# A change to a kernel

A Trainium2 kernel in raw Bass. Each change is traced through the code before it is run; then its result is given, and at the end why.

## The kernel

This version passes the check below. Parts that the changes do not touch are left out, as marked.

~~~python
from contextlib import ExitStack
import concourse.bass as bass
from concourse import mybir
F32 = mybir.dt.float32
F32R = mybir.dt.float32r
F16 = mybir.dt.float16
I32 = mybir.dt.int32
I16 = mybir.dt.int16
ALU = mybir.AluOpType
ACT = mybir.ActivationFunctionType
AX = mybir.AxisListType
P = 128
EPS = 1e-5
def wait_count(eng, sem, n):
# ... lines 15 to 23 stand in the diff
    NC = B * TC
    KC = C // P
    HC = H // P
    GT = 4
    NG = NC // GT
    GB = TC // GT
# ... lines 30 to 34 left out
    ST = NU * HC
    BITS, RB = 15, 3
    KT = 2 ** RB - 1
    ROUNDS = BITS // RB
    HB = B // 2
# ... lines 40 to 45 stand in the diff
    x_v = x.rearrange("b (p c) d -> b p c d", c=TC)
    out_v = out.rearrange("b (p c) d -> p b c d", c=TC)
    xn_v = xn_dram.rearrange("(b p c) d -> p b c d", b=B, c=TC)
    out_rows = out.rearrange("b t d -> (b t) d")
    with ExitStack() as stack:
        def sb(name, shape, dt):
            return stack.enter_context(nc.sbuf_tensor(name, shape, dt))
        def sem(name):
            return stack.enter_context(nc.semaphore(name))
        bank = [stack.enter_context(nc.psum_tensor(f"bank{i}", [P, 512], F32)) for i in range(4)]
        wide = stack.enter_context(nc.psum_tensor("wide", [P, 4, 512], F32))
# ... lines 57 to 59 left out
        before = sb("before", [P, P], F16)
        ones_row = sb("ones_row", [1, P], F32)
        slot_no = sb("slot_no", [P, P, TC], F16)
        tok_no = sb("tok_no", [P, B, E, TC], F16)
        warm = sb("warm", [P, 1], F32)
        go_on = sb("go_on", [P, HB, E, TC], F16)
        row0 = sb("row0", [P, B * LB], F32)
        neghalf = sb("neghalf", [P, NC], F32)
# ... lines 68 to 108 stand in the diff
        nb2 = sb("nb2", [P, NC], F32)
        gmax = sb("gmax", [P, NC], F32)
        gsum = sb("gsum", [P, NC], F32)
        prob = sb("prob", [P, B, TC, E], F32)
        upper = sb("upper", [P, B, TC, E], I32)
        lower = sb("lower", [P, B, TC, E], I32)
        key = sb("key", [P, B, TC, E], I16)
        above_found = sb("above_found", [P, B, TC, E], F32)
# ... lines 117 to 120 left out
        over = sb("over", [P, B, TC, KT * E], F16)
        reached = sb("reached", [P, B, KT + 1, E], I16)
        mask = [sb(f"mask{h}", [P, 2, HB, E, TC], F16) for h in range(2)]
        upto = [sb(f"upto{h}", [P, 2, HB, E, TC], F16) for h in range(2)]
        place = [sb(f"place{h}", [P, 2, HB, E, TC], F16) for h in range(2)]
        slot_any = sb("slot_any", [P, B, E, TC], F16)
        second = sb("second", [P, B, E, TC], F16)
        slot_of = sb("slot_of", [P, B, E, TC], F16)
        tok_val = sb("tok_val", [P, B, E, LB, TC], F16)
# ... lines 130 to 137 stand in the diff
        w2lo = sb("w2lo", [P, HC, C], F32R)
        xg = [sb(f"xg{g}", [P, NL, CX], F32) for g in range(NU)]
        pcol = [sb(f"pcol{g}", [P, NL], F32) for g in range(NU)]
        xhi = [sb(f"xhi{g}", [P, KC, UT], F32R) for g in range(NU)]
        xlo = [sb(f"xlo{g}", [P, KC, UT], F32R) for g in range(NU)]
        hraw = [sb(f"hraw{i}", [P, UT], F32) for i in range(2)]
        hhi = [sb(f"hhi{i}", [P, UT], F32R) for i in range(4)]
        hlo = [sb(f"hlo{i}", [P, UT], F32R) for i in range(4)]
# ... lines 146 to 159 stand in the diff
        qk_ready = sem("qk_ready")
        qk_bias_ready = sem("qk_bias_ready")
        wvT_ready = sem("wvT_ready")
# ... lines 163 to 174 stand in the diff
        exp_done = sem("exp_done")
        prb_turned = sem("prb_turned")
        prbT_ready = sem("prbT_ready")
        attended = sem("attended")
        rinv_ready = sem("rinv_ready")
        extra_ready = sem("extra_ready")
        x1_ready = sem("x1_ready")
# ... lines 182 to 184 left out
        nb2_ready = sem("nb2_ready")
# ... lines 186 to 209 left out
        raw_loaded = sem("raw_loaded")
# ... lines 211 to 226 left out
        dve_passed = sem("dve_passed")
        pe_passed = sem("pe_passed")
        pool_passed = sem("pool_passed")
# ... lines 230 to 249 stand in the diff
            return ap[:, h * HB:(h + 1) * HB]
        def columns_of(ap, g):
            return ap[:, bass.ts(g, GT)]
        def xcols(g):
            return x_all[:].rearrange("p b c d -> p (b c) d")[:, bass.ts(g, GT), 0:C]
        def extra_cols(g):
            return x_all[:].rearrange("p b c d -> p (b c) d")[:, bass.ts(g, GT), C:CX]
        def run_experts(eng, body):
            with eng.Fori(0, E - 1) as e:
                body(e, False)
            body(E - 1, True)
        block = stack.enter_context(nc.Block())
# ... lines 262 to 284 stand in the diff
                    sp.dma_start(out_g[:, g // GB, g % GB], xcols(g)).then_inc(rows_stored, 16)
# ... lines 286 to 292 stand in the diff
            def load_next(e, last):
                if not last:
                    sp.wait_ge(w2_split, HC * (e + 1))
                    sp.dma_start(w1raw[:], w1_v[:, e + 1]).then_inc(raw_loaded, 16)
                    sp.dma_start(w2raw[:], w2_v[:, e + 1]).then_inc(raw_loaded, 16)
            w1_v = w1.rearrange("e (k p) h -> p e k h", p=P)
            w2_v = w2.rearrange("e (k p) d -> p e k d", p=P)
            run_experts(sp, load_next)
        @block.gpsimd
        def _(pool):
            pool.memset(identf[:], 0.0).then_inc(bits_set, 1)
            pool.memset(before[:], 1.0).then_inc(bits_set, 1)
            pool.memset(ones_row[:], 1.0).then_inc(consts, 1)
# ... lines 306 to 311 stand in the diff
                               pattern=[[-1, P]], channel_multiplier=1).then_inc(consts, 1)
            pool.affine_select(out=before[:], in_=before[:], compare_op=ALU.is_gt, fill=0.0, base=0,
                               pattern=[[1, P]], channel_multiplier=-1).then_inc(consts, 1)
            pool.memset(onesb[:], 1.0).then_inc(consts, 1)
            pool.memset(floor_[:], 0).then_inc(consts, 1)
            pool.memset(go_on[:, :, :, 0:1], 0.0).then_inc(consts, 1)
            pool.iota(step_wide[:], [[0, ROUNDS], [1, KT + 1], [0, E]], base=0, channel_multiplier=0).then_inc(consts, 1)
            pool.iota(slot_no[:], [[1, P], [0, TC]], base=1, channel_multiplier=0,
                      allow_small_or_imprecise_dtypes=True).then_inc(consts, 1)
            pool.iota(tok_no[:], [[0, B * E], [1, TC]], base=0, channel_multiplier=TC,
                      allow_small_or_imprecise_dtypes=True).then_inc(consts, 1)
            pool.iota(row0[:], [[T, B], [0, LB]], base=0, channel_multiplier=0,
                      allow_small_or_imprecise_dtypes=True).then_inc(consts, 1)
            pool.wait_ge(consts, N_CONST)
# ... lines 326 to 335 stand in the diff
            def factors(lo, hi, n):
                pool.wait_ge(ve2_ready, n)
                pool.tensor_tensor(rs2[:, lo:hi], ve2[:, lo:hi], neghalf[:, lo:hi], ALU.pow).then_inc(rstd2, 1)
            run_steps(pool, step, {NG + 1: lambda: factors(0, NC - 3 * GT, 1),
                                   NG + 2: lambda: factors(NC - 3 * GT, NC - GT, 2)})
            factors(NC - GT, NC, 3)
# ... lines 342 to 347 left out
            def scatter(g, e):
                for i in range(NL):
# ... lines 350 to 352 left out
                    pool.indirect_dma_start(out=out_rows, out_offset=at, in_=ysb[g][:, i, :], in_offset=None,
                                            compute_op=ALU.add).then_inc(rows_added, 16)
# ... lines 355 to 371 left out
                pool.sem_inc(settled, 1)
            pool.wait_ge(rows_stored, 16 * NG)
            pool.sem_inc(settled, 1)
# ... lines 375 to 428 stand in the diff
            act.wait_ge(rows_stored, 16 * NG)
            act.wait_ge(nb2_ready, 1)
            def normalise(g):
                m, rs = columns_of(nb2, g), columns_of(rs2, g)
                for i in range(GT):
                    a = act.activation(xcols(g)[:, i, :], xcols(g)[:, i, :], ACT.Identity, bias=m[:, i:i + 1],
                                       scale=rs[:, i:i + 1])
# ... lines 436 to 439 left out
            act.activation(x_all[:, :, :, C:C + E].rearrange("p b c e -> p (b c) e"),
                           prob[:].rearrange("p b c e -> p (b c) e"), ACT.Copy).then_inc(xn2_ready, 1)
# ... lines 442 to 444 left out
            def w1_part(j, n):
                act.activation(w1hi[:, j], w1raw[:, :, bass.ts(j, P)], ACT.Copy).then_inc(w1_hi, 1)
            def w2_part(j, n):
                act.activation(w2hi[:, j], w2raw[:, j], ACT.Copy).then_inc(w2_hi, 1)
            act.wait_ge(raw_loaded, 32)
# ... lines 450 to 453 left out
            def x_part(g, k, n, src=2):
                act.wait_ge(xg_turned, n)
                act.activation(xhi[g][:, k], bank[src][:], ACT.Copy).then_inc(x_hi, 1)
            def gelu(s, n):
# ... lines 458 to 460 left out
                act.activation(hraw[s % 2][:], bank[s % 2][:], ACT.Gelu).then_inc(gelu_done, 1)
            def y_rows(g, e):
# ... lines 463 to 465 left out
                for i in range(NL):
                    if i % 2 == 0:
                        act.wait_ge(bank_done, (NL // 2) * (NU * e + g) + i // 2 + 1)
                    act.activation(ysb[g][:, i, :], bank[4 + 2 * g + i // 2][:, (i % 2) * C:(i % 2 + 1) * C],
                                       ACT.Copy, scale=pcol[g][:, i:i + 1]).then_inc(y_ready, 1)
# ... lines 471 to 474 left out
            def expert(e, last):
                for s in range(ST):
# ... lines 477 to 483 left out
                    if s == HC - 1 and not last:
                        act.wait_ge(raw_loaded, 32 * (e + 2))
                    if HC - 1 <= s < 2 * HC - 1 and not last:
                        j = s - (HC - 1)
                        act.wait_ge(ff1_done, ST * e + HC + j + 1)
                        w1_part(j, 0)
                    if s > HC and not last:
                        j = s - HC - 1
                        act.wait_ge(ff2_done, (HC - 1) * (NU * e + 1) + j + 1)
# ... lines 493 to 495 left out
                    if s % HC == HC - 1:
                        y_rows(s // HC, e)
            run_experts(act, expert)
        @block.tensor
# ... lines 500 to 531 stand in the diff
                                      start=(k == 0), stop=(k == KC - 1))
                t.then_inc(folded, 1)
                for k in range(KC):
                    t = pe.matmul(wide[:, 1, 0:B * S], bq_sb[:, k:k + 1].to_broadcast([P, P]), kT[:, k, :],
# ... lines 536 to 541 stand in the diff
                                  qk[:, k, 0, S:SX], start=(k == 0), stop=(k == KC - 1))
                for k in range(KC):
                    t = pe.matmul(wide[0:1, 2, 64:64 + EX], bv_col[:, k:k + 1], qk[:, k, 0, S:SX],
# ... lines 545 to 557 stand in the diff
                    turn(dst[:, 0:P], identf[:])
# ... lines 559 to 606 stand in the diff
                        pe.wait_ge(over_ready[h][b], r + 1)
                        for c in range(TC):
                            t = pe.matmul(counts(h)[:, b, E:], onesb[:], over[:, h * HB + b, c, :],
                                          start=(c == 0), stop=(c == TC - 1))
                    t.then_inc(counted[h], 1)
            def rank_bases(h):
                pe.wait_ge(summed[h], 2)
                sums = upto[h][:].rearrange("p m b e c -> p (m b e) c")[:, :, TC - 1]
# ... lines 615 to 631 left out
            def ff1(s, n, e):
# ... lines 633 to 635 left out
                if g == 0:
                    pe.wait_ge(w1_split, HC * e + j + 1)
# ... lines 638 to 647 left out
            def ff2(s, n, e):
                g, j = s // HC, s % HC
                if g == 0:
                    pe.wait_ge(w2_split, HC * e + j + 1)
# ... lines 652 to 689 left out
                    if 1 <= s <= B and not last:
                        list_batch(s - 1, e + 1)
                    ff2(s, ST * e + s, e)
# ... lines 693 to 760 stand in the diff
                    keep_wait(dve, dve_passed)
# ... lines 762 to 780 stand in the diff
            dve.wait_ge(rstd2, 3)
            dve.tensor_tensor(logits[:], x_all[:, :, :, C:C + E].rearrange("p b c e -> p (b c) e"),
                              rs2[:].unsqueeze(2).to_broadcast([P, NC, E]), ALU.mult).then_inc(soft, 1)
            dve.wait_ge(soft, 1)
# ... lines 785 to 791 stand in the diff
            dve.reciprocal(gmax[:], gsum[:]).then_inc(soft, 1)
            dve.wait_ge(soft, 5)
            dve.tensor_tensor(pr, pr, gmax[:].unsqueeze(2).to_broadcast([P, NC, E]), ALU.mult).then_inc(soft, 1)
            def flat(ap):
                return ap.rearrange("p b c e -> p (b c e)")
            def try_bits(h, r, n):
                full = [P, HB, KT + 1, E]
                dve.tensor_tensor(half(cand, h), half(floor_, h).unsqueeze(2).to_broadcast(full),
                                  step_bits[:, bass.ds(r, 1)].to_broadcast(full), ALU.bitwise_or).then_inc(cand_ready[h], 1)
            def compare(h, b, n):
                dve.wait_ge(cand_ready[h], n + 1)
                dve.tensor_tensor(
                    half(over, h)[:, b].rearrange("p c (k e) -> p c k e", k=KT),
                    half(key, h)[:, b].unsqueeze(2).to_broadcast([P, TC, KT, E]),
                    half(cand, h)[:, b, 1:].unsqueeze(1).to_broadcast([P, TC, KT, E]), ALU.is_ge).then_inc(over_ready[h][b], 1)
            def keep_reached(h, n):
                dve.wait_ge(counted[h], n + 1)
                dve.scalar_tensor_tensor(out=half(reached, h).rearrange("p b k e -> p b (k e)"), in0=counts(h),
                                         scalar=float(CAP), in1=half(cand, h).rearrange("p b k e -> p b (k e)"),
                                         op0=ALU.is_ge, op1=ALU.mult).then_inc(reached_ready[h], 1)
# ... lines 812 to 870 left out
            dve.scalar_tensor_tensor(out=flat(above_found[:]), in0=flat(above_found[:]), scalar=float(2 ** BITS),
                                     in1=flat(lower[:]), op0=ALU.mult, op1=ALU.add).then_inc(key_parts, 1)
# ... lines 873 to 878 left out
            def place_chosen(h):
# ... lines 880 to 890 left out
                for m in range(2):
                    dve.wait_ge(masks[h], m + 1)
                    dve.tensor_tensor_scan(flat(upto[h][:, m]), flat(go_on[:]), flat(mask[h][:, m]), 0.0, ALU.mult,
                                           ALU.add).then_inc(summed[h], 1)
                dve.wait_ge(summed[h], 2)
                dve.wait_ge(ranked[h], 1)
                dve.tensor_tensor(place[h][:].rearrange("p m b e c -> p (m b e) c"),
                                  upto[h][:].rearrange("p m b e c -> p (m b e) c"),
                                  bank[2 + 2 * h][:, 0:2 * HB * E].unsqueeze(2).to_broadcast([P, 2 * HB * E, TC]),
                                  ALU.add).then_inc(placed[h], 1)
                dve.wait_ge(placed[h], 1)
                dve.tensor_tensor(place[h][:].rearrange("p m b e c -> p (m b e c)"),
                                  place[h][:].rearrange("p m b e c -> p (m b e c)"),
                                  mask[h][:].rearrange("p m b e c -> p (m b e c)"), ALU.mult).then_inc(placed[h], 1)
                dve.wait_ge(placed[h], 2)
                dve.tensor_tensor(flat(half(slot_any, h)), flat(place[h][:, 0]), flat(place[h][:, 1]),
                                  ALU.add).then_inc(placed[h], 1)
# ... lines 908 to 911 left out
                dve.scalar_tensor_tensor(out=flat(half(slot_of, h)), in0=flat(half(second, h)), scalar=-float(P),
                                         in1=flat(half(slot_any, h)), op0=ALU.mult, op1=ALU.add).then_inc(placed[h], 1)
                tv = half(tok_val, h).rearrange("p b e l c -> p (b e) l c")
                tn = half(tok_no, h).rearrange("p b e c -> p (b e) c")
                dve.tensor_tensor(tv[:, :, 1, :], half(second, h).rearrange("p b e c -> p (b e) c"), tn,
                                  ALU.mult).then_inc(placed[h], 1)
                dve.wait_ge(placed[h], 6)
                dve.tensor_tensor(tv[:, :, 0, :], tn, tv[:, :, 1, :], ALU.subtract).then_inc(placed[h], 1)
# ... lines 920 to 923 left out
            def index_list(g, e, src=3):
                dve.wait_ge(listed[g], UB * (e + 1))
                dve.tensor_tensor(gidx[:, g * NL:(g + 1) * NL], bank[src][:, g * NL:(g + 1) * NL],
                                  row0[:, g * NL:(g + 1) * NL], ALU.add).then_inc(gidx_ready[g], 1)
            def x_rest_part(g, k, n, src=2):
                dve.wait_ge(x_hi, n)
                dve.tensor_tensor(xlo[g][:, k], bank[src][:], xhi[g][:, k].bitcast(F32), ALU.subtract).then_inc(x_split, 1)
            def prob_column(g, e):
                dve.tensor_copy(pcol[g][:].unsqueeze(2), xg[g][:, :, C:C + E][:, :, bass.ds(e, 1)]).then_inc(pcol_ready, 1)
            def split_h(s, n):
# ... lines 934 to 936 left out
                dve.tensor_tensor(hlo[s % 4][:], hraw[s % 2][:], hhi[s % 4][:].bitcast(F32),
                                  ALU.subtract).then_inc(h_split, 1)
            def w1_rest(j, n):
                dve.wait_ge(w1_hi, n + 1)
                dve.tensor_tensor(w1lo[:, j], w1raw[:, :, bass.ts(j, P)], w1hi[:, j].bitcast(F32),
                                  ALU.subtract).then_inc(w1_split, 1)
            def w2_rest(j, n):
                dve.wait_ge(w2_hi, n + 1)
                dve.tensor_tensor(w2lo[:, j], w2raw[:, j], w2hi[:, j].bitcast(F32),
                                  ALU.subtract).then_inc(w2_split, 1)
# ... lines 947 to 965 left out
            def expert(e, last):
                for s in range(ST):
# ... lines 968 to 990 left out
                    if HC - 1 <= s < 2 * HC - 1 and not last:
                        j = s - (HC - 1)
                        w1_rest(j, HC * (e + 1) + j)
                    if s > HC and not last:
                        j = s - HC - 1
                        w2_rest(j, HC * (e + 1) + j)
# ... lines 997 to 1004 stand in the diff
    from concourse import mybir as _mybir
# ... lines 1006 to 1013 stand in the diff
    build(nc, *args)
    r = _run(nc, [arrays], core_ids=[0])
    return r.results[0]["out_0_dram"]
~~~

## The check

Each version is built for the chip and then run in the instruction-level simulator with its race detector on. The run must end, and the outputs must be finite and agree with the reference within bounds. A version can fail by a data race, a semaphore race, a deadlock, NaN or inf, wrong values, a read of memory that it has not written, or a refusal by the build. The simulator fills memory that was never written with NaN and refuses most reads of bytes that still belong to an earlier tile.

## Change 1, to the kernel above

~~~diff
--- before.py
+++ after.py
@@ -15,9 +15,9 @@
     if isinstance(n, int) and n <= 0:
         return
     eng.wait_ge(sem, n)
-def build(nc, x, ctx_in, Wq, bq, Wk, bk, Wv, bv, gate_w, w1, w2, out):
+def build(nc, x, xT, ctxT_in, Wq, WkT, Wv, WvT, bv, small, w1, w2, out):
     B, T, C = x.shape
-    S = ctx_in.shape[1]
+    S = ctxT_in.shape[1] // B
     E, _, H = w1.shape
     CAP = 2 * T // E
     TC = T // P
@@ -40,6 +40,8 @@
     EX = E + 1
     SX = S + EX
     CX = C + EX
+    VX = CX + 1
+    GP = GT * P
     assert UB == HB and NU == 2
     assert KC == 2 and UT == 512 and B * S == 2 * P and NC * E == 256
     xn_dram = nc.dram_tensor("xn_rows", (B * T, CX), F32, kind="Internal").ap()
@@ -68,41 +70,39 @@
         inv_c = sb("inv_c", [P, P], F32)
         step_wide = sb("step_wide", [P, ROUNDS, KT + 1, E], I32)
         step_bits = sb("step_bits", [P, ROUNDS, KT + 1, E], I16)
-        wk_sb = sb("wk_sb", [P, KC, C], F32)
         wq_sb = sb("wq_sb", [P, KC, C], F32)
         wv_sb = sb("wv_sb", [P, KC, C], F32)
-        ctx_sb = sb("ctx_sb", [P, KC, C], F32)
-        bk_sb = sb("bk_sb", [P, KC], F32)
-        bq_sb = sb("bq_sb", [P, KC], F32)
-        bv_ext = sb("bv_ext", [1, CX], F32)
-        bv_col = sb("bv_col", [P, KC], F32)
-        gate_sb = sb("gate_sb", [P, KC, E], F32)
+        wq_mean = sb("wq_mean", [P, KC], F32)
+        small_sb = sb("small_sb", [P, KC * (3 + E)], F32)
+        bk_sb, bq_sb, bv_col = (small_sb[:, i * KC:(i + 1) * KC] for i in range(3))
+        gate_sb = small_sb[:, 3 * KC:].rearrange("p (k e) -> p k e", k=KC)
+        bv_ext = sb("bv_ext", [1, VX], F32)
         ctxT = sb("ctxT", [P, KC, B * S], F32)
         wkT = sb("wkT", [P, KC, C], F32)
-        wvT = sb("wvT", [P, KC, CX], F32)
+        wvT = sb("wvT", [P, KC, VX], F32)
         kT = sb("kT", [P, KC, B * S], F32)
         qk = sb("qk", [P, KC, B, SX], F32)
         qk_bias = sb("qk_bias", [P, B, S], F32)
-        v_sb = sb("v_sb", [S, B, CX], F32)
-        v_odd = sb("v_odd", [P, B // 2, CX], F32)
+        v_sb = sb("v_sb", [S, B, VX], F32)
+        v_odd = sb("v_odd", [P, B // 2, VX], F32)
         x_all = sb("x_all", [P, B, TC, CX], F32)
         st1 = sb("st1", [P, GT, 6], F32)
         mv1 = sb("mv1", [P, GT, 2], F32)
         ve1 = sb("ve1", [P, NC], F32)
+        raw = sb("raw", [P, 4, KC, GP], F32)
+        w1raw = raw[:, 0:2].rearrange("p a k n -> p (a k n)").rearrange("p (k h) -> p k h", k=KC)
+        w2raw = raw[:, 2:4].rearrange("p a k n -> p (a k n)").rearrange("p (j d) -> p j d", j=HC)
+        assert KC * H == 2 * KC * GP and HC * C == 2 * KC * GP
         rs1 = sb("rs1", [P, NC], F32)
-        nm1 = sb("nm1", [P, NC], F32)
         ysb = [sb(f"ysb{g}", [P, NL, C], F32) for g in range(NU)]
         assert NL == GT
-        xc, sq = ysb
-        xcT = sb("xcT", [P, KC, GT * P], F32)
-        score = sb("score", [P, GT, S], F32)
-        nmax = sb("nmax", [P, GT], F32)
-        prb = sb("prb", [P, GT, S], F32)
-        psums = sb("psums", [P, GT], F32)
+        sq = ysb[0]
+        score = [sb(f"score{i}", [P, GT, S], F32) for i in range(2)]
+        nmax = [sb(f"nmax{i}", [P, GT], F32) for i in range(2)]
+        prb = [sb(f"prb{i}", [P, GT, S], F32) for i in range(2)]
         prbT = sb("prbT", [S, GT * P], F32)
         rinv = sb("rinv", [P, GT], F32)
         logits = sb("logits", [P, NC, E], F32)
-        nm2 = sb("nm2", [P, NC], F32)
         ss2 = sb("ss2", [P, NC], F32)
         ve2 = sb("ve2", [P, NC], F32)
         rs2 = sb("rs2", [P, NC], F32)
@@ -130,8 +130,6 @@
         onehot = sb("onehot", [P, B, P, TC], F16)
         gidx = sb("gidx", [P, B * LB], I32)
         sidx = sb("sidx", [P, B * LB], I32)
-        w1raw = sb("w1raw", [P, KC, H], F32)
-        w2raw = sb("w2raw", [P, HC, C], F32)
         w1hi = sb("w1hi", [P, HC, KC, P], F32R)
         w1lo = sb("w1lo", [P, HC, KC, P], F32R)
         w2hi = sb("w2hi", [P, HC, C], F32R)
@@ -146,14 +144,14 @@
         kv_loaded = sem("kv_loaded")
         q_loaded = sem("q_loaded")
         v_loaded = sem("v_loaded")
-        x_first = sem("x_first")
-        x_second = sem("x_second")
-        x_rest = sem("x_rest")
+        small_loaded = sem("small_loaded")
+        x_loaded = [sem(f"x_loaded{g}") for g in range(NG)]
+        xT_loaded = [sem(f"xT_loaded{g}") for g in range(NG)]
+        wq_summed = sem("wq_summed")
+        wq_ready = sem("wq_ready")
         consts = sem("consts")
         bits_set = sem("bits_set")
         folded = sem("folded")
-        ctxT_ready = sem("ctxT_ready")
-        wkT_ready = sem("wkT_ready")
         kT0_ready = sem("kT0_ready")
         kT1_ready = sem("kT1_ready")
         gate_ready = sem("gate_ready")
@@ -163,12 +161,8 @@
         v_ready = sem("v_ready")
         v_moved = sem("v_moved")
         stats1 = sem("stats1")
-        mean1 = sem("mean1")
         var1 = sem("var1")
         rstd1 = sem("rstd1")
-        xc_ready = sem("xc_ready")
-        xc_turned = sem("xc_turned")
-        xcT_ready = sem("xcT_ready")
         scored = sem("scored")
         score_ready = sem("score_ready")
         max_ready = sem("max_ready")
@@ -230,20 +224,16 @@
         def keep_wait(eng, passed):
             eng.sem_inc(passed, 1)
         LAST = 4
-        N_CONST = 13
+        N_CONST = 15
         def active(j, stage):
-            return not isinstance(j, int) or 0 <= j - stage < NG
+            return 0 <= j - stage < NG
         def run_steps(eng, body, after={}):
-            for j in range(LAST + 1):
+            for j in range(NG + LAST):
                 body(j)
                 if j in after:
                     after[j]()
-            with eng.Fori(LAST + 1, NG) as j:
-                body(j)
-            for j in range(NG, NG + LAST):
-                body(j)
-                if j in after:
-                    after[j]()
+        def score_bank(g):
+            return bank[g % 2][:, 0:GT * SX].rearrange("p (i s) -> p i s", i=GT)
         def counts(h):
             return bank[h][:, 0:HB * (KT + 1) * E].rearrange("p (b n) -> p b n", b=HB)
         def half(ap, h):
@@ -262,23 +252,20 @@
         @block.sync
         def _(sp):
             x_g = x.rearrange("b (p q c) d -> p b q c d", q=GB, c=GT)
-            sp.dma_start(wk_sb[:], Wk.rearrange("(k p) d -> p k d", p=P)).then_inc(kv_loaded, 16)
-            sp.dma_start(ctx_sb[:], ctx_in.rearrange("b s d -> (b s) d").rearrange("(k p) d -> p k d", p=P)).then_inc(kv_loaded, 16)
-            sp.dma_start(bk_sb[:], bk.rearrange("(k p) -> p k", p=P), allow_slow_non_contiguous=True).then_inc(kv_loaded, 16)
-            sp.dma_start(xcols(0), x_g[:, 0, 0]).then_inc(x_first, 16)
+            xT_g = xT.rearrange("(k p) b n -> p k b n", p=P)
+            sp.dma_start(wkT[:], WkT.rearrange("(k p) d -> p k d", p=P)).then_inc(kv_loaded, 16)
             sp.dma_start(wq_sb[:], Wq.rearrange("(k p) d -> p k d", p=P)).then_inc(q_loaded, 16)
-            sp.dma_start(bq_sb[:], bq.rearrange("(k p) -> p k", p=P), allow_slow_non_contiguous=True).then_inc(q_loaded, 16)
-            sp.dma_start(gate_sb[:], gate_w.rearrange("(k p) e -> p k e", p=P)).then_inc(q_loaded, 16)
-            sp.dma_start(xcols(1), x_g[:, 0, 1]).then_inc(x_second, 16)
-            sp.dma_start(wv_sb[:], Wv.rearrange("(k p) d -> p k d", p=P)).then_inc(v_loaded, 16)
-            sp.dma_start(bv_ext[:, 0:C], bv.rearrange("(a d) -> a d", a=1)).then_inc(v_loaded, 16)
-            sp.dma_start(bv_col[:], bv.rearrange("(k p) -> p k", p=P), allow_slow_non_contiguous=True).then_inc(v_loaded, 16)
-            for b in range(1, B):
-                sp.dma_start(x_all[:, b, :, 0:C], x_v[b]).then_inc(x_rest, 16)
-            sp.dma_start(w1raw[:], w1[0].rearrange("(k p) h -> p k h", p=P)).then_inc(raw_loaded, 16)
-            sp.dma_start(w2raw[:], w2[0].rearrange("(k p) d -> p k d", p=P)).then_inc(raw_loaded, 16)
+            def load_turned(g):
+                sp.dma_start(raw[:, g % 4], xT_g[:, :, g // GB, g % GB * GP:(g % GB + 1) * GP]).then_inc(xT_loaded[g], 16)
+            for g in range(NG):
+                if g < 4:
+                    load_turned(g)
+                sp.dma_start(xcols(g), x_g[:, g // GB, g % GB]).then_inc(x_loaded[g], 16)
             out_g = out.rearrange("b (p q c) d -> p b q c d", q=GB, c=GT)
             def step(j):
+                if active(j, 1) and j - 1 + 4 < NG:
+                    sp.wait_ge(scored, j)
+                    load_turned(j - 1 + 4)
                 if active(j, 4):
                     g = j - 4
                     sp.wait_ge(x1_ready, GT * (g + 1))
@@ -286,7 +273,11 @@
             def odd_values():
                 sp.wait_ge(v_ready, 2)
                 sp.dma_start(v_sb[:, 1:B:2, :], v_odd[S:P]).then_inc(v_moved, 16)
-            run_steps(sp, step, {2: odd_values})
+            def first_weights():
+                sp.wait_ge(scored, NG)
+                sp.dma_start(w1raw[:], w1[0].rearrange("(k p) h -> p k h", p=P)).then_inc(raw_loaded, 16)
+                sp.dma_start(w2raw[:], w2[0].rearrange("(k p) d -> p k d", p=P)).then_inc(raw_loaded, 16)
+            run_steps(sp, step, {2: odd_values, NG + 1: first_weights})
             for b in range(B):
                 sp.wait_ge(xn2_ready, GB * (b + 1) + 1)
                 sp.dma_start(xn_v[:, b], x_all[:, b]).then_inc(xn_stored, 16)
@@ -306,6 +297,8 @@
             pool.memset(inv_c[:], 1.0 / C).then_inc(consts, 1)
             pool.memset(qk[:, :, :, SX - 1:SX], 1.0 / C).then_inc(consts, 1)
             pool.memset(neghalf[:], -0.5).then_inc(consts, 1)
+            pool.memset(wvT[:, :, CX:VX], 0.0).then_inc(consts, 1)
+            pool.memset(bv_ext[:, CX:VX], 1.0).then_inc(consts, 1)
             pool.memset(go_on[:], 1.0).then_inc(bits_set, 1)
             pool.wait_ge(bits_set, 3)
             pool.affine_select(out=identf[:], in_=identf[:], compare_op=ALU.not_equal, fill=1.0, base=0,
@@ -326,10 +319,6 @@
             def step(j):
                 if active(j, 0):
                     g = j
-                    wait_count(pool, xc_turned, KC * g)
-                    pool.wait_ge(mean1, g + 1)
-                    pool.tensor_tensor(xc[:], xcols(g), columns_of(nm1, g).unsqueeze(2).to_broadcast([P, GT, C]),
-                                       ALU.add).then_inc(xc_ready, 1)
                     pool.wait_ge(var1, g + 1)
                     pool.tensor_tensor(columns_of(rs1, g), columns_of(ve1, g), neghalf[:, 0:GT],
                                        ALU.pow).then_inc(rstd1, 1)
@@ -375,54 +364,52 @@
             run_experts(pool, expert)
         @block.scalar
         def _(act):
-            act.wait_ge(folded, 1)
-            act.activation(ctxT[:].rearrange("p k s -> p (k s)"), bank[0][:], ACT.Copy).then_inc(ctxT_ready, 1)
-            def setup():
-                act.wait_ge(kv_loaded, 48)
-                act.wait_ge(folded, 3)
+            act.dma_start(ctxT[:], ctxT_in.rearrange("(k p) s -> p k s", p=P)).then_inc(kv_loaded, 16)
+            act.dma_start(small_sb[:], small).then_inc(small_loaded, 16)
+            act.dma_start(wvT[:, :, 0:C], WvT.rearrange("(k p) d -> p k d", p=P)).then_inc(v_loaded, 16)
+            act.dma_start(wv_sb[:], Wv.rearrange("(k p) d -> p k d", p=P)).then_inc(v_loaded, 16)
+            act.dma_start(bv_ext[:, 0:C], bv.rearrange("(a d) -> a d", a=1)).then_inc(v_loaded, 16)
+            def keys():
+                act.wait_ge(small_loaded, 16)
+                act.wait_ge(folded, 1)
                 act.activation(kT[:, 0], bank[3][:, 0:256], ACT.Identity, bias=bk_sb[:, 0:1]).then_inc(kT0_ready, 1)
-                act.wait_ge(folded, 5)
-                act.activation(wvT[:, :, 0:C], bank[2][:].rearrange("p (k s) -> p k s", k=KC), ACT.Copy).then_inc(wvT_ready, 1)
             def folded_keys():
-                act.wait_ge(folded, 6)
+                act.wait_ge(folded, 4)
                 act.activation(qk[:, :, :, 0:S], wide[:, 0].rearrange("p (k b s) -> p k b s", k=KC, b=B),
                                ACT.Copy).then_inc(qk_ready, 1)
-                act.wait_ge(folded, 8)
+                act.wait_ge(folded, 6)
                 act.activation(wvT[:, :, C:CX], wide[:, 2, 16:16 + KC * EX].rearrange("p (k s) -> p k s", k=KC),
                                ACT.Copy).then_inc(wvT_ready, 1)
                 act.activation(bv_ext[:, C:CX], wide[0:1, 2, 64:64 + EX], ACT.Copy).then_inc(wvT_ready, 1)
             def values():
-                act.wait_ge(folded, 9)
+                act.wait_ge(folded, 7)
                 for b in range(2):
                     dst = v_sb[:, 0:B:2, :] if b == 0 else v_odd[S:P]
-                    act.activation(dst, wide[b * S:(b + 1) * S, 0:B // 2, 0:CX], ACT.Copy).then_inc(v_ready, 1)
+                    act.activation(dst, wide[b * S:(b + 1) * S, 0:B // 2, 0:VX], ACT.Copy).then_inc(v_ready, 1)
             def step(j):
                 if active(j, 3):
                     g = j - 3
                     act.wait_ge(prb_turned, g + 1)
                     act.activation(prbT[:], bank[3][0:S, :], ACT.Copy).then_inc(prbT_ready, 1)
-                if active(j, 1):
-                    g = j - 1
-                    for k in range(KC):
-                        act.wait_ge(xc_turned, KC * g + k + 1)
-                        act.activation(xcT[:, k], bank[k][:], ACT.Copy).then_inc(xcT_ready, 1)
                 if active(j, 4):
                     g = j - 4
                     wait_count(act, squared, GT * g)
-                    act.wait_ge(extra_ready, g + 1)
-                    m, ss = columns_of(nm2, g), columns_of(ss2, g)
+                    m, ss = extra_cols(g)[:, :, E:EX], columns_of(ss2, g)
                     for i in range(GT):
                         act.wait_ge(x1_ready, GT * g + i + 1)
-                        act.activation(sq[:, i, :], xcols(g)[:, i, :], ACT.Square, bias=m[:, i:i + 1],
+                        act.activation(sq[:, i, :], xcols(g)[:, i, :], ACT.Square, bias=m[:, i, :], scale=-1.0,
                                        accum_out=ss[:, i:i + 1]).then_inc(squared, 1)
                 if active(j, 2):
                     g = j - 2
+                    act.wait_ge(score_ready, g + 1)
+                    act.activation(extra_cols(g), score_bank(g)[:, :, S:SX], ACT.Copy).then_inc(extra_ready, 1)
                     act.wait_ge(max_ready, g + 1)
+                    wait_count(act, prb_turned, g - 1)
                     for i in range(GT):
-                        a = act.activation(prb[:, i, :], score[:, i, :], ACT.Exp, bias=nmax[:, i:i + 1],
-                                           accum_out=psums[:, i:i + 1])
+                        a = act.activation(prb[g % 2][:, i, :], score[g % 2][:, i, :], ACT.Exp, bias=nmax[g % 2][:, i:i + 1])
                     a.then_inc(exp_done, 1)
-            run_steps(act, step, {0: setup, 1: folded_keys, 2: values})
+            keys()
+            run_steps(act, step, {0: folded_keys, 1: values})
             act.wait_ge(soft, 3)
             pr = prob[:].rearrange("p b c e -> p (b c e)")
             act.activation(pr, pr, ACT.Exp).then_inc(gexp, 1)
@@ -500,32 +487,21 @@
         def _(pe):
             def turn(dst, src, ident=identf):
                 return pe.transpose(dst, src, ident[:])
-            pe.wait_ge(consts, N_CONST)
-            pe.wait_ge(kv_loaded, 48)
-            for dst, src in ((bank[0], ctx_sb), (bank[1], wk_sb)):
-                for k in range(KC):
-                    for r in range(2):
-                        t = turn(dst[:, k * 256 + r * P:k * 256 + (r + 1) * P], src[:, r, k * P:(k + 1) * P])
-                t.then_inc(folded, 1)
-            pe.wait_ge(ctxT_ready, 1)
-            pe.wait_ge(wkT_ready, 1)
+            pe.wait_ge(kv_loaded, 32)
             for m in range(KC):
                 for k in range(KC):
                     t = pe.matmul((bank[3][:, 0:256], wide[:, 3, 0:256])[m], wkT[:, k, m * P:(m + 1) * P], ctxT[:, k, :],
                                   start=(k == 0), stop=(k == KC - 1))
-            t.then_inc(folded, 1)
-            pe.wait_ge(q_loaded, 48)
+                t.then_inc(folded, 1)
+            pe.wait_ge(consts, N_CONST)
+            pe.wait_ge(small_loaded, 16)
             for k in range(KC):
                 t = pe.matmul(wide[:, 2, 0:E], inv_c[:], gate_sb[:, k, :], start=(k == 0), stop=(k == KC - 1))
-            t.then_inc(folded, 1)
-            pe.wait_ge(v_loaded, 48)
-            for k in range(KC):
-                for r in range(2):
-                    t = turn(bank[2][:, k * 256 + r * P:k * 256 + (r + 1) * P], wv_sb[:, r, k * P:(k + 1) * P])
             t.then_inc(folded, 1)
             def folded_keys():
                 pe.wait_ge(kT0_ready, 1)
                 pe.wait_ge(kT1_ready, 1)
+                pe.wait_ge(wq_ready, KC)
                 for m in range(KC):
                     for k in range(KC):
                         t = pe.matmul(wide[:, 0, m * 256:(m + 1) * 256], wq_sb[:, k, m * P:(m + 1) * P], kT[:, k, :],
@@ -536,6 +512,7 @@
                                   start=(k == 0), stop=(k == KC - 1))
                 t.then_inc(folded, 1)
                 pe.wait_ge(gate_ready, KC)
+                pe.wait_ge(v_loaded, 48)
                 for r in range(KC):
                     for k in range(KC):
                         pe.matmul(wide[:, 2, 16 + r * EX:16 + (r + 1) * EX], wv_sb[:, k, r * P:(r + 1) * P],
@@ -545,13 +522,13 @@
                                   start=(k == 0), stop=(k == KC - 1))
                 t.then_inc(folded, 1)
             def values():
-                pe.wait_ge(wvT_ready, 3)
+                pe.wait_ge(wvT_ready, 2)
                 pe.wait_ge(qk_ready, 1)
                 pe.wait_ge(qk_bias_ready, 1)
                 for q in range(B // 2):
                     for k in range(KC):
-                        pe.matmul(wide[:, q, 0:CX], ctxT[:, k, q * P:(q + 1) * P], wvT[:, k, :], start=(k == 0), stop=False)
-                    t = pe.matmul(wide[:, q, 0:CX], ones_row[:], bv_ext[:], start=False, stop=True)
+                        pe.matmul(wide[:, q, 0:VX], ctxT[:, k, q * P:(q + 1) * P], wvT[:, k, :], start=(k == 0), stop=False)
+                    t = pe.matmul(wide[:, q, 0:VX], ones_row[:], bv_ext[:], start=False, stop=True)
                 t.then_inc(folded, 1)
             def keep_warm(dst, n):
                 for _ in range(n):
@@ -559,48 +536,40 @@
             def odd_values():
                 pe.wait_ge(v_moved, 16)
             def step(j):
-                if active(j, 2):
-                    g = j - 2
-                    pe.wait_ge(xcT_ready, KC * (g + 1))
-                    if isinstance(g, int) and g == 0:
-                        pe.wait_ge(qk_ready, 1)
-                    wait_count(pe, max_ready, g)
-                    for i in range(GT):
-                        for k in range(KC):
-                            t = pe.matmul(bank[2][:, i * SX:(i + 1) * SX], xcT[:, k, i * P:(i + 1) * P],
-                                          qk[:, k, bass.ds(g // GB, 1), :], start=(k == 0), stop=(k == KC - 1))
-                    t.then_inc(scored, 1)
                 if active(j, 3):
                     g = j - 3
-                    if isinstance(g, int) and g == NG - 1:
+                    if g == NG - 1:
                         keep_warm(bank[0], 8)
                     pe.wait_ge(exp_done, g + 1)
                     wait_count(pe, prbT_ready, g)
                     keep_wait(pe, pe_passed)
                     for i in range(GT):
-                        t = turn(bank[3][0:S, i * P:(i + 1) * P], prb[:, i, :])
+                        t = turn(bank[3][0:S, i * P:(i + 1) * P], prb[g % 2][:, i, :])
                     t.then_inc(prb_turned, 1)
-                    if isinstance(g, int) and g == NG - 1:
+                    if g == NG - 1:
                         keep_warm(bank[0], 6)
                 if active(j, 1):
                     g = j - 1
-                    pe.wait_ge(xc_ready, g + 1)
-                    wait_count(pe, xcT_ready, KC * g)
-                    for k in range(KC):
-                        for i in range(GT):
-                            t = turn(bank[k][:, i * P:(i + 1) * P], xc[:, i, k * P:(k + 1) * P])
-                        t.then_inc(xc_turned, 1)
+                    pe.wait_ge(xT_loaded[g], 16)
+                    if g == 0:
+                        pe.wait_ge(qk_ready, 1)
+                    wait_count(pe, score_ready, g - 1)
+                    wait_count(pe, extra_ready, g - 1)
+                    for i in range(GT):
+                        for k in range(KC):
+                            t = pe.matmul(score_bank(g)[:, i], raw[:, g % 4, k, i * P:(i + 1) * P], qk[:, k, g // GB, :],
+                                          start=(k == 0), stop=(k == KC - 1))
+                    t.then_inc(scored, 1)
                 if active(j, 3):
                     g = j - 3
-                    if isinstance(g, int) and g == 0:
+                    if g == 0:
                         pe.wait_ge(v_ready, 2)
                     pe.wait_ge(prbT_ready, g + 1)
                     wait_count(pe, x1_ready, GT * g)
                     for i in range(GT):
-                        t = pe.matmul(wide[:, i, 0:CX], prbT[:, i * P:(i + 1) * P],
-                                      v_sb[:, bass.ds(g // GB, 1), :], start=True, stop=True)
+                        t = pe.matmul(wide[:, i, 0:VX], prbT[:, i * P:(i + 1) * P], v_sb[:, g // GB, :], start=True, stop=True)
                     t.then_inc(attended, 1)
-            run_steps(pe, step, {1: folded_keys, 2: values, 4: odd_values})
+            run_steps(pe, step, {0: folded_keys, 1: values, 4: odd_values})
             with pe.Fori(0, 2 * ROUNDS) as r:
                 for h in range(2):
                     for b in range(HB):
@@ -693,68 +662,64 @@
             run_experts(pe, expert)
         @block.vector
         def _(dve):
+            dve.wait_ge(q_loaded, 16)
+            dve.tensor_reduce(wq_mean[:], wq_sb[:], AX.X, ALU.add).then_inc(wq_summed, 1)
+            dve.wait_ge(wq_summed, 1)
+            dve.tensor_scalar(wq_mean[:], wq_mean[:], 1.0 / C, None, ALU.mult).then_inc(wq_summed, 1)
+            dve.wait_ge(wq_summed, 2)
+            for k in range(KC):
+                dve.tensor_scalar(wq_sb[:, k], wq_sb[:, k], wq_mean[:, k:k + 1], None, ALU.subtract).then_inc(wq_ready, 1)
+            dve.wait_ge(small_loaded, 16)
+            dve.wait_ge(folded, 2)
+            dve.tensor_scalar(kT[:, 1], wide[:, 3, 0:256], bk_sb[:, 1:2], None, ALU.add).then_inc(kT1_ready, 1)
+            dve.wait_ge(folded, 3)
+            for k in range(KC):
+                dve.tensor_tensor(qk[:, k, :, S:S + E], gate_sb[:, k].unsqueeze(1).to_broadcast([P, B, E]),
+                                  wide[:, 2, 0:E].unsqueeze(1).to_broadcast([P, B, E]),
+                                  ALU.subtract).then_inc(gate_ready, 1)
             dve.wait_ge(consts, N_CONST)
             for r in range(ROUNDS):
                 dve.tensor_scalar(step_wide[:, r], step_wide[:, r], BITS - RB * (r + 1), None,
                                   ALU.logical_shift_left).then_inc(bits_ready, 1)
             dve.wait_ge(bits_ready, ROUNDS)
             dve.tensor_copy(step_bits[:], step_wide[:]).then_inc(bits_ready, 1)
-            dve.wait_ge(folded, 2)
-            dve.tensor_copy(wkT[:].rearrange("p k s -> p (k s)"), bank[1][:]).then_inc(wkT_ready, 1)
-            def setup():
-                dve.wait_ge(folded, 3)
-                dve.tensor_scalar(kT[:, 1], wide[:, 3, 0:256], bk_sb[:, 1:2], None, ALU.add).then_inc(kT1_ready, 1)
-                dve.wait_ge(folded, 4)
-                for k in range(KC):
-                    dve.tensor_tensor(qk[:, k, :, S:S + E], gate_sb[:, k].unsqueeze(1).to_broadcast([P, B, E]),
-                                      wide[:, 2, 0:E].unsqueeze(1).to_broadcast([P, B, E]),
-                                      ALU.subtract).then_inc(gate_ready, 1)
             def bias():
-                dve.wait_ge(folded, 7)
+                dve.wait_ge(folded, 5)
                 dve.tensor_copy(qk_bias[:].rearrange("p b s -> p (b s)"), wide[:, 1, 0:B * S]).then_inc(qk_bias_ready, 1)
             def step(j):
-                if isinstance(j, int) and j < 3:
-                    dve.wait_ge((x_first, x_second, x_rest)[j], 16 * (1, 1, B - 1)[j])
                 if active(j, 4):
                     g = j - 4
                     rows = x_all[:].rearrange("p b c d -> p (b c) d")[:, bass.ts(g, GT), :]
-                    def residual(i):
+                    dve.wait_ge(attended, g + 1)
+                    dve.reciprocal(rinv[:].unsqueeze(2), wide[:, :, CX:VX]).then_inc(rinv_ready, 1)
+                    dve.wait_ge(extra_ready, g + 1)
+                    dve.wait_ge(rinv_ready, g + 1)
+                    for i in range(GT):
                         dve.scalar_tensor_tensor(out=rows[:, i, :], in0=wide[:, i, 0:CX], scalar=rinv[:, i:i + 1],
                                                  in1=rows[:, i, :], op0=ALU.mult, op1=ALU.add).then_inc(x1_ready, 1)
-                    dve.wait_ge(attended, g + 1)
-                    dve.wait_ge(rinv_ready, g + 1)
+                if active(j, 2):
+                    g = j - 2
+                    dve.wait_ge(rstd1, g + 1)
+                    dve.wait_ge(scored, g + 1)
+                    wait_count(dve, exp_done, g - 1)
+                    if g == 0:
+                        dve.wait_ge(qk_bias_ready, 1)
                     for i in range(GT):
-                        residual(i)
-                    dve.wait_ge(x1_ready, GT * (g + 1))
-                    dve.scalar_tensor_tensor(out=columns_of(nm2, g).unsqueeze(2), in0=rows[:, :, C + E:CX], scalar=-1.0,
-                                             in1=columns_of(nm1, g).unsqueeze(2),
-                                             op0=ALU.mult, op1=ALU.add).then_inc(extra_ready, 1)
+                        t = dve.scalar_tensor_tensor(out=score[g % 2][:, i, :], in0=score_bank(g)[:, i, 0:S],
+                                                     scalar=columns_of(rs1, g)[:, i:i + 1], in1=qk_bias[:, g // GB, :],
+                                                     op0=ALU.mult, op1=ALU.add)
+                    t.then_inc(score_ready, 1)
                 if active(j, 0):
                     g = j
+                    dve.wait_ge(x_loaded[g], 16)
                     keep_wait(dve, dve_passed)
                     for i in range(GT):
                         t = dve.bn_stats(st1[:, i, :], xcols(g)[:, i, :])
                     t.then_inc(stats1, 1)
                 if active(j, 2):
                     g = j - 2
-                    dve.wait_ge(rstd1, g + 1)
-                    dve.wait_ge(scored, g + 1)
-                    wait_count(dve, exp_done, g)
-                    if isinstance(g, int) and g == 0:
-                        dve.wait_ge(qk_bias_ready, 1)
-                    for i in range(GT):
-                        t = dve.scalar_tensor_tensor(out=score[:, i, :], in0=bank[2][:, i * SX:i * SX + S],
-                                                     scalar=columns_of(rs1, g)[:, i:i + 1],
-                                                     in1=qk_bias[:, bass.ds(g // GB, 1), :].rearrange("p b s -> p (b s)"),
-                                                     op0=ALU.mult, op1=ALU.add)
-                    t.then_inc(score_ready, 1)
-                    dve.tensor_copy(extra_cols(g),
-                                    bank[2][:, 0:GT * SX].rearrange("p (i s) -> p i s", i=GT)[:, :, S:SX])
-                if active(j, 3):
-                    g = j - 3
-                    dve.wait_ge(exp_done, g + 1)
-                    wait_count(dve, x1_ready, GT * g)
-                    dve.reciprocal(rinv[:], psums[:]).then_inc(rinv_ready, 1)
+                    dve.wait_ge(score_ready, g + 1)
+                    dve.tensor_reduce(nmax[g % 2][:], score[g % 2][:], AX.X, ALU.max, negate=True).then_inc(max_ready, 1)
                 if active(j, 0):
                     g = j
                     dve.wait_ge(stats1, 2 * g + 1)
@@ -762,19 +727,12 @@
                     for i in range(GT):
                         t = dve.bn_aggr(mv1[:, i, :], st1[:, i, :])
                     t.then_inc(stats1, 1)
-                if active(j, 2):
-                    g = j - 2
-                    dve.wait_ge(score_ready, g + 1)
-                    dve.tensor_reduce(nmax[:], score[:], AX.X, ALU.max, negate=True).then_inc(max_ready, 1)
-                if active(j, 0):
-                    g = j
                     dve.wait_ge(stats1, 2 * g + 2)
-                    dve.tensor_scalar(columns_of(nm1, g), mv1[:, :, 0], -1.0, None, ALU.mult).then_inc(mean1, 1)
                     dve.tensor_scalar(columns_of(ve1, g), mv1[:, :, 1], EPS, None, ALU.add).then_inc(var1, 1)
             def variances(lo, hi):
                 dve.wait_ge(squared, hi)
                 dve.tensor_scalar(ve2[:, lo:hi], ss2[:, lo:hi], 1.0 / C, EPS, ALU.mult, ALU.add).then_inc(ve2_ready, 1)
-            run_steps(dve, step, {0: setup, 1: bias, NG + 1: lambda: variances(0, NC - 3 * GT),
+            run_steps(dve, step, {1: bias, NG + 1: lambda: variances(0, NC - 3 * GT),
                                   NG + 2: lambda: variances(NC - 3 * GT, NC - GT)})
             variances(NC - GT, NC)
             pr = prob[:].rearrange("p b c e -> p (b c) e")
@@ -785,7 +743,8 @@
             dve.tensor_reduce(gmax[:], logits[:], AX.X, ALU.max).then_inc(soft, 1)
             dve.wait_ge(soft, 2)
             dve.tensor_tensor(pr, logits[:], gmax[:].unsqueeze(2).to_broadcast([P, NC, E]), ALU.subtract).then_inc(soft, 1)
-            dve.tensor_tensor(nb2[:], nm2[:], rs2[:], ALU.mult).then_inc(nb2_ready, 1)
+            dve.scalar_tensor_tensor(out=nb2[:].unsqueeze(2), in0=x_all[:].rearrange("p b c d -> p (b c) d")[:, :, C + E:CX],
+                                     scalar=-1.0, in1=rs2[:].unsqueeze(2), op0=ALU.mult, op1=ALU.mult).then_inc(nb2_ready, 1)
             dve.wait_ge(gexp, 1)
             dve.tensor_reduce(gsum[:], pr, AX.X, ALU.add).then_inc(soft, 1)
             dve.wait_ge(soft, 4)
@@ -997,8 +956,29 @@
                     if s + 2 < ST or not last:
                         split_h(s + 2, ST * e + s + 2)
             run_experts(dve, expert)
-_INS = ['x', 'ctx_1024', 'L0_xattn_Wq', 'L0_xattn_bq', 'L0_xattn_Wk', 'L0_xattn_bk', 'L0_xattn_Wv', 'L0_xattn_bv',
-        'L0_ffn_gate_w', 'L0_ffn_w1', 'L0_ffn_w2']
+def layout(inputs):
+    import numpy as _np
+    x = inputs['x']
+    ctx = inputs['ctx_1024']
+    Wk, Wv = inputs['L0_xattn_Wk'], inputs['L0_xattn_Wv']
+    gate = inputs['L0_ffn_gate_w']
+    B, T, C = x.shape
+    KC, TC = C // P, T // P
+    def columns(v):
+        return _np.reshape(v, (KC, P)).T
+    small = _np.concatenate([columns(inputs['L0_xattn_bk']), columns(inputs['L0_xattn_bq']), columns(inputs['L0_xattn_bv']),
+                             _np.reshape(_np.transpose(_np.reshape(gate, (KC, P, -1)), (1, 0, 2)), (P, -1))], axis=1)
+    return [('x', x),
+            ('x_turned', _np.reshape(_np.transpose(_np.reshape(x, (B, P, TC, C)), (3, 0, 2, 1)), (C, B, T))),
+            ('ctx_turned', _np.reshape(ctx, (-1, C)).T),
+            ('Wq', inputs['L0_xattn_Wq']),
+            ('Wk_turned', Wk.T),
+            ('Wv', Wv),
+            ('Wv_turned', Wv.T),
+            ('bv', inputs['L0_xattn_bv']),
+            ('small', small),
+            ('w1', inputs['L0_ffn_w1']),
+            ('w2', inputs['L0_ffn_w2'])]
 def kernel(**inputs):
     import numpy as _np
     import concourse.bacc as _bacc
@@ -1006,8 +986,8 @@
     from concourse.bass_utils import run_bass_kernel_spmd as _run
     nc = _bacc.Bacc("TRN2", target_bir_lowering=False, num_devices=1)
     arrays, args = {}, []
-    for name in _INS:
-        a = _np.ascontiguousarray(inputs[name])
+    for name, data in layout(inputs):
+        a = _np.ascontiguousarray(data)
         arrays[f"in_{name}_dram"] = a
         args.append(nc.dram_tensor(f"in_{name}_dram", a.shape, _mybir.dt.from_np(a.dtype), kind="ExternalInput").ap())
     args.append(nc.dram_tensor("out_0_dram", inputs['x'].shape, _mybir.dt.float32, kind="ExternalOutput").ap())
~~~

### Trace

1. Hunks in order.
- `build` takes `xT, ctxT_in, WkT, WvT, small`; adds `VX = CX + 1`, `GP = 512`.
- SBUF: `small_sb` views, `wq_mean`, `raw[P,4,KC,GP]` aliased by `w1raw` (slots 0:2) and `w2raw` (2:4); `score`, `nmax`, `prb` doubled; `nm1`, `nm2`, `psums`, `xc`, `xcT` removed.
- Semaphores: `x_loaded[g]`, `xT_loaded[g]`, `small_loaded`, `wq_summed`, `wq_ready` added.
- `N_CONST` 13 to 15; `run_steps` unrolled; `score_bank(g)` = bank[g%2].
- SP: slot loads, `first_weights`. Pool: two memsets, `xc` add removed.
- ACT: five DMAs, extras copy, Square with `scale=-1.0`. PE: transposes removed, `folded` renumbered, scores at stage 1.
- DVE: Wq centring, `rinv` from `wide[:, :, CX:VX]`, `nb2`. Host `layout`.

2. Sizes. `KC == 2` gives C=256. `NL == GT`, `UT == 512`, `UB == HB`, `NU == 2` and `B*S == 256` fit B=4, S=64; the ACT copy `wide[b*S:(b+1)*S]` agrees. `NC*E == 256` with `TC // GT == GB` and the loads of quarter 0 and 1 fit E=8, NC=32, NG=8, GB=2. SX=73, GT*SX=292 and VX=266, both under 512. `raw` replaces `w1raw`, `w2raw` at equal size by the assert; SBUF shrinks. Semaphores grow by about 10 net.

3. Counts. `folded`: 1 bank3, 2 wide[3], 3 gate mean, 4 qk, 5 bias, 6 wvT extras, 7 values. ACT waits 1, 4, 6, 7; DVE waits 2, 3, 5: all match. `kv_loaded` 32 = wkT + ctxT, `v_loaded` 48 = three DMAs, `q_loaded` 16, `wvT_ready` 2, `consts` +2 = 15. Every DMA wait is a full count.

4. PSUM in setup. wide[0] qk is written after `kT0_ready`, `kT1_ready`, `wq_ready`. wide[2] columns 16.. are written after `gate_ready` KC, so DVE has finished wide[2,0:E]. `values` overwrites wide[0], wide[1] after `qk_ready`, `qk_bias_ready`. Attend g=0 writes wide[0..3] after `v_ready` 2, which follows `folded` 7, hence `wvT_ready` 2. bank3's first transpose waits `exp_done` 1, later than `kT0_ready`. Setup is ordered.

5. First writers. `wvT[:, :, CX:VX]`, `bv_ext[:, CX:VX]`: Pool memsets, PE passed `consts` 15. `wvT[:, :, 0:C]`: DMA, PE waits `v_loaded` 48 in `folded_keys`. `bq_sb`, `bv_col`, `gate_sb`: `small_loaded` on PE, ACT, DVE. `wq_sb` in place: `wq_summed` 2, then `wq_ready`. DMA into `wvT[..0:C]` and memset of column CX touch disjoint bytes.

6. `raw` slots. Scores g read slot g%4 after `xT_loaded[g]`. SP step j=1: `scored` ≥1, loads g=4 into slot 0; j=4: `scored` ≥4, loads g=7 into slot 3. `first_weights` after step 9 waits `scored` 8. SP step 2's `odd_values` needs `v_ready` 2, from PE `values` after PE step 1, which needs only `xT_loaded[0]`. PE scores g=5 (step 6) need SP step 2, reachable. No cycle on SP.

7. Score bank. PE writes bank[g%2] after `score_ready` and `extra_ready` ≥ g-1, meaning both readers of g-2 finished. Can ACT's extras copy and DVE's score read collide? The Trainium skill, PSUM — Partial Sum Buffer, counts read against read in one bank as a collision; `act.wait_ge(score_ready, g + 1)` serialises them. `keep_warm(bank[0])` at g=7 (step 10) follows scores g=7 in PE step 8 and attend g=6 in step 9. Readers of bank0 for g=6: DVE score and ACT extras precede `exp_done` 7, which PE waited for in step 9; ACT's extras copy precedes the Exp on a strict FIFO queue. Scores g=7 sit in bank1. No collision.

8. Double buffers. `score[g%2]`: DVE waits `exp_done` g-1, so Exp g-2 is done; that also frees `nmax[g%2]`. `prb[g%2]`: ACT waits `prb_turned` g-1. `prbT`: ACT copy g waits `prb_turned` g+1; attend g-1 reads `prbT` earlier on PE, and the Trainium skill, PSUM — Partial Sum Buffer, states matmuls complete in program order.

9. `rinv`. The removed block held `wait_count(dve, x1_ready, GT * g)`. Is the write-after-read on `rinv` open? Reciprocal g waits `attended` g+1, and attend g on PE waits `x1_ready` GT*g. The chain restores it. Residual reads `rinv` after `rinv_ready` g+1, extras after `extra_ready` g+1. `wide` is rewritten by attend g+1 after `x1_ready` GT*(g+1), which follows the reciprocal.

10. Deadlock walk. PE step j: transposes g=j-3 need `exp_done` j-2 (ACT step j-1); scores g=j-1 need `extra_ready` j-2 (ACT step j-1); attend g=j-3 needs `x1_ready` 4(j-3) (DVE step j, g=j-4 first block, needing `attended` j-3 from PE step j-1). ACT step j: prbT, then Square g=j-4 (DVE step j), then `score_ready` j-1 (DVE step j, needs `scored` j-1 from PE step j-1). `bias` runs after DVE step 1, needing `folded` 5 from PE step 0. DVE step 2 follows it. `odd_values` on PE after step 4 precedes attend g=2 (batch 1) in step 5. All waits are met.

11. `mv1` reuse. bn_aggr g writes `mv1`; the reader for g-1 is the `ve1` tensor_scalar, signalling `var1`. One line after `dve.wait_ge(stats1, 2 * g + 1)` is left out (`keep_wait` stands there). Earlier, the score block waited `rstd1`. Before: stage 2 g=j-2 waits `rstd1` j-1, covering `var1` of j-2 only, in both versions; the j-1 write-after-read is same-engine with bn_stats and a `stats1` wait between, and DVE's queue is strict FIFO. `st1` is likewise covered by `stats1` 2g. The residual on `xcols(g)` comes long after its bn_stats.

12. Values. `kT` contraction: `lhsT = wq_sb[:, k, m cols]`, so partitions are contracted with `kT` and output index m is x's feature. Centring x equals subtracting from qk its mean over m, the free axis of `wq_sb`; `tensor_reduce(..., AX.X)` gives [P,KC] over that axis. Correct. Gate columns are already centred; column SX-1 now yields mean(x) itself, the residual adds rinv times the mean of v, so column C+E holds mean(x1). Previously xc's mean was about 0 and `nm2 = -extra + nm1`, the same total. Square computes (m - x)^2, correct; `nb2 = -mean*rs2`, correct. Column CX of v is 1, so `wide[..., CX]` is the probability sum. `x_turned` index (c, p) with slice `g % GB * GP` gives tile i = c, matching `xcols`. `small` order bk, bq, bv, gate (k e) matches. Old `wkT[p,k,s] = Wk[s, kP+p]` equals `Wk.T`.

13. Square bias and `nb2`. The bias column is written by the same residual that raises `x1_ready`. `nb2` reads after `squared` waits; `normalise` waits `nb2_ready` and writes columns 0:C only. The bias is a [P,1] fp32 SBUF slice, legal. Is `sq` = ysb[0] safe? `squared` wait is kept.

14. Removed Pool waits (`xc_turned`, `mean1`) guarded only `xc`. ACT's first weight split waits `raw_loaded` 32, still two DMAs.

15. No fault was established. The riskiest new accesses are the reload of `raw` slots, closed by `sp.wait_ge(scored, j)` and `sp.wait_ge(scored, NG)`, and the two-engine read of `score_bank`, closed by `act.wait_ge(score_ready, g + 1)`. Residual risk lies in same-engine reuse of `mv1` and uncentred rounding. The forecast is a pass.

Verdict before the run: it passes the check (chance of passing: 72 in 100).

### Result

The version passed the check. It also gave the right result on a Trainium2 chip.

## Why change 1 passed

A near version failed with a data race:

~~~text
PsumBankConflict: PSUM bank conflict (core 0): Activation READ(bank0) and the earlier DVE READ(bank0) both use PSUM bank 0, partitions 0-31, and nothing orders them: the earlier instruction is DVE instruction #36 and engine Activation is only synchronized with DVE instructions through #32.
[cut]
~~~

From that version to this one:

~~~diff
--- before.py
+++ after.py
@@ -392,8 +392,4 @@
                     act.wait_ge(prb_turned, g + 1)
                     act.activation(prbT[:], bank[3][0:S, :], ACT.Copy).then_inc(prbT_ready, 1)
-                if active(j, 2):
-                    g = j - 2
-                    act.wait_ge(scored, g + 1)
-                    act.activation(extra_cols(g), score_bank(g)[:, :, S:SX], ACT.Copy).then_inc(extra_ready, 1)
                 if active(j, 4):
                     g = j - 4
@@ -406,4 +402,6 @@
                 if active(j, 2):
                     g = j - 2
+                    act.wait_ge(score_ready, g + 1)
+                    act.activation(extra_cols(g), score_bank(g)[:, :, S:SX], ACT.Copy).then_inc(extra_ready, 1)
                     act.wait_ge(max_ready, g + 1)
                     wait_count(act, prb_turned, g - 1)
~~~

The riskiest place is `score_bank(g)`. DVE reads columns `0:S` of it for the scores, and the new ACT copy reads columns `S:SX` of the same bank. Before the change both reads stood on DVE, so only DVE read a group's scores. The Trainium skill, PSUM — Partial Sum Buffer, states that two engines on one bank and quadrant at once collide, read against read and at disjoint columns included.

The line that keeps it right is `act.wait_ge(score_ready, g + 1)`. `score_ready` is raised by the last of the four DVE score instructions, so ACT starts after DVE has left the bank. PE rewrites the bank two groups later, for group `g + 2`, only after `score_ready` and `extra_ready` reach `g + 1`.

The near version had `act.wait_ge(scored, g + 1)` before the copy. DVE waits on the same `scored` count, so PE released both readers together. The message reports this: Activation READ(bank0) against DVE READ(bank0), with Activation synchronized only through #32 while the DVE read is #36. The pair is likely the extras copy and a score instruction of g=0; the message names no lines. Message and skill page agree. The near version on a chip: not run.

The trace in hindsight. Step 7 decided it, naming the read-against-read collision and its closing wait. Step 3's "Every DMA wait is a full count" holds, and so does step 2's "grow by about 10 net": 19 semaphores are added and 9 removed. Two statements are false. Step 6 says that PE step 1 "needs only `xT_loaded[0]`", but for `g == 0` it also waits for `qk_ready` 1; the order it argues for still holds. Step 11 says that one line before the `bn_aggr` loop "is left out", but the kernel prints it: `keep_wait(dve, dve_passed)`, which only increments a semaphore. Step 11's "`rstd1` j-1, covering `var1` of j-2 only" holds, and its closing rested on queue order and on the `bn_stats` and the `stats1` wait between. Step 2 inferred B=4, S=64, E=8 and NG=8 from asserts and slices, not printed shapes. The result settles the `mv1` and `st1` reuse and the uncentred rounding for these inputs.

To carry over. When one of two reads of a PSUM bank and quadrant moves to another engine, check that one reader is ordered after the other, as here by a wait on the other reader's semaphore, and not only that both come after the matmul, even if the columns are disjoint.
